# A change to a kernel

A Trainium2 kernel in Tile for eight cores. Each change is traced through the code before it is run; then its result is given, and at the end why.

## The reference

~~~python
import numpy as np
import jax
import jax.numpy as jnp
def _softmax(x, axis=-1):
    return jax.nn.softmax(x, axis=axis)
def _gelu(x):
    return jax.nn.gelu(x, approximate=True)
def _silu(x):
    return jax.nn.silu(x)
def _sigmoid(x):
    return jax.nn.sigmoid(x)
def _layernorm(x, axis=-1, eps=1e-05):
    m = jnp.mean(x, axis=axis, keepdims=True)
    v = jnp.var(x, axis=axis, keepdims=True)
    return (x - m) / jnp.sqrt(v + eps)
def _scatter_add(tgt, idx, src, axis=0):
    return tgt.at[idx].add(src)
def _segment_sum(src, seg, n):
    return jax.ops.segment_sum(src, seg, n)
kernel_name = 'mk_rec_standalone_d1_rec_r8_ec5f32'
def setup_float32(seed: int=0):
    np.random.seed(seed)
    _w = jnp.asarray
    def _rec_inputs():
        import jax
        import jax.numpy as jnp
        _rk = jax.random.key(0)
        r_x0 = jax.random.bernoulli(jax.random.fold_in(_rk, 1), 1e-05, (1024, 12500)).astype(jnp.float32)
        r_x1 = jax.random.bernoulli(jax.random.fold_in(_rk, 2), 2e-05, (1024, 6250)).astype(jnp.float32)
        r_x2 = jax.random.bernoulli(jax.random.fold_in(_rk, 3), 5e-05, (1024, 2500)).astype(jnp.float32)
        r_x3 = jax.random.bernoulli(jax.random.fold_in(_rk, 4), 0.0001, (1024, 1250)).astype(jnp.float32)
        r_x4 = jax.random.bernoulli(jax.random.fold_in(_rk, 5), 0.0002, (1024, 625)).astype(jnp.float32)
        r_x5 = jax.random.bernoulli(jax.random.fold_in(_rk, 6), 0.0005, (1024, 250)).astype(jnp.float32)
        r_x6 = jax.random.bernoulli(jax.random.fold_in(_rk, 7), 0.001, (1024, 1000)).astype(jnp.float32)
        r_x7 = jax.random.bernoulli(jax.random.fold_in(_rk, 8), 0.002, (1024, 500)).astype(jnp.float32)
        r_x8 = jax.random.bernoulli(jax.random.fold_in(_rk, 9), 0.005, (1024, 200)).astype(jnp.float32)
        r_x9 = jax.random.bernoulli(jax.random.fold_in(_rk, 10), 0.01, (1024, 100)).astype(jnp.float32)
        return (r_x0, r_x1, r_x2, r_x3, r_x4, r_x5, r_x6, r_x7, r_x8, r_x9)
    r_x0, r_x1, r_x2, r_x3, r_x4, r_x5, r_x6, r_x7, r_x8, r_x9 = _rec_inputs()
    def _L0_rec_setup():
        import jax, jax.numpy as jnp
        import numpy as np
        VOCABS = [12500, 6250, 2500, 1250, 625, 250, 1000, 500, 200, 100]
        BATCH = 1024
        EMB_DIM = 64
        key = jax.random.key(0)
        inp = {}
        for i, v in enumerate(VOCABS):
            key, k_idx, k_w = jax.random.split(key, 3)
            idx = jax.random.randint(k_idx, (BATCH,), 0, v)
            inp[f'x{i}'] = jax.nn.one_hot(idx, v, dtype=jnp.float32)
            inp[f'w{i}'] = jax.random.normal(k_w, (v, EMB_DIM), dtype=jnp.float32) * 0.05
        return inp
    _L0_rec_all = _L0_rec_setup()
    _L0_rec_in = {k: v for k, v in _L0_rec_all.items() if k in ('w0', 'w1', 'w2', 'w3', 'w4', 'w5', 'w6', 'w7', 'w8', 'w9')}
    del _L0_rec_all
    return {'r_x0': r_x0, 'r_x1': r_x1, 'r_x2': r_x2, 'r_x3': r_x3, 'r_x4': r_x4, 'r_x5': r_x5, 'r_x6': r_x6, 'r_x7': r_x7, 'r_x8': r_x8, 'r_x9': r_x9, 'L0_rec_w0': _L0_rec_in['w0'], 'L0_rec_w1': _L0_rec_in['w1'], 'L0_rec_w2': _L0_rec_in['w2'], 'L0_rec_w3': _L0_rec_in['w3'], 'L0_rec_w4': _L0_rec_in['w4'], 'L0_rec_w5': _L0_rec_in['w5'], 'L0_rec_w6': _L0_rec_in['w6'], 'L0_rec_w7': _L0_rec_in['w7'], 'L0_rec_w8': _L0_rec_in['w8'], 'L0_rec_w9': _L0_rec_in['w9']}
def reference_float32(r_x0, r_x1, r_x2, r_x3, r_x4, r_x5, r_x6, r_x7, r_x8, r_x9, L0_rec_w0, L0_rec_w1, L0_rec_w2, L0_rec_w3, L0_rec_w4, L0_rec_w5, L0_rec_w6, L0_rec_w7, L0_rec_w8, L0_rec_w9):
    import jax
    import jax.numpy as jnp
    def _L0_rec_ref(x0, x1, x2, x3, x4, x5, x6, x7, x8, x9, w0, w1, w2, w3, w4, w5, w6, w7, w8, w9):
        import jax, jax.numpy as jnp
        import numpy as np
        VOCABS = [12500, 6250, 2500, 1250, 625, 250, 1000, 500, 200, 100]
        BATCH = 1024
        EMB_DIM = 64
        xs = [x0, x1, x2, x3, x4, x5, x6, x7, x8, x9]
        ws = [w0, w1, w2, w3, w4, w5, w6, w7, w8, w9]
        embs = [jnp.dot(x, w) for x, w in zip(xs, ws)]
        emb_sum = embs[0]
        q_emb = jnp.dot(xs[0] ** 2, ws[0] ** 2)
        for i in range(1, len(xs)):
            emb_sum = emb_sum + embs[i]
            q_emb = q_emb + jnp.dot(xs[i] ** 2, ws[i] ** 2)
        fm_ans = 0.5 * (emb_sum ** 2 - q_emb)
        return jnp.concatenate([fm_ans] + embs, axis=-1)
    y = _L0_rec_ref(r_x0, r_x1, r_x2, r_x3, r_x4, r_x5, r_x6, r_x7, r_x8, r_x9, L0_rec_w0, L0_rec_w1, L0_rec_w2, L0_rec_w3, L0_rec_w4, L0_rec_w5, L0_rec_w6, L0_rec_w7, L0_rec_w8, L0_rec_w9)
    return y
_drawn_inputs = setup_float32
def setup_float32(seed=0):
    import zlib
    import numpy as np
    out = dict(_drawn_inputs(seed))
    spreads = {}
    factors = {}
    for name, (base, spread) in spreads.items():
        noise = np.random.default_rng([zlib.crc32(name.encode()), seed]).standard_normal(out[name].shape)
        drawn = base * np.exp(spread * noise) if base else spread * noise
        out[name] = jnp.asarray(drawn.astype(out[name].dtype))
    for name, factor in factors.items():
        out[name] = (out[name] * factor).astype(out[name].dtype)
    return out
def setup_inputs():
    return {k: jnp.asarray(v).astype(jnp.bfloat16) for k, v in setup_float32(0).items()}
def reference(**inputs):
    out = reference_float32(**{k: v.astype(jnp.float32) for k, v in inputs.items()})
    return jax.tree.map(lambda v: v.astype(jnp.bfloat16), out)
~~~

## The kernel

This version passes the check below.

~~~python
import math
import numpy as np
from concourse import bass, mybir
from concourse.libnrt import PhysicalAddress, get_dma_mask_from_physical, logical_to_physical_core_id
BF = mybir.dt.bfloat16
F32 = mybir.dt.float32
U32 = mybir.dt.uint32
ET = mybir.EngineType
ACTF = mybir.ActivationFunctionType
ALU = mybir.AluOpType
V = [12500, 6250, 2500, 1250, 625, 250, 1000, 500, 200, 100]
NH = 8
XW = 896
NXT = 4
NPS = 3
ROLE = [0, 6, 7, 1, 2, 3, 4, 5]
END = 1000
def input_shard_spec():
    return {}
class Part:
    def __init__(self, table, off, g0, starts, width, lo=0, hi=None):
        self.t, self.off, self.g0, self.starts, self.width = table, off, g0, starts, width
        self.lo, self.hi = lo, hi
def plan(role):
    if role == 0:
        segs = [(0, 5), (320, 5)]
        parts = [(0, 0, 0, [9940 + 640 * g for g in range(4)], 640)]
    elif role <= 5:
        segs = [(0, 4), (256, 4), (512, 5)]
        base, wd, t = {1: (0, 828, 0), 2: (3312, 828, 0), 3: (6624, 829, 0), 4: (0, 782, 1), 5: (3122, 782, 1)}[role]
        parts = [(t, 0, 0, [base + wd * g for g in range(4)], wd)]
    elif role == 6:
        segs = [(0, 5), (320, 5), (640, 4)]
        parts = [
            (2, 0, 0, [0, 620, 1240, 1860], 640),
            (7, 640, 0, [0, 248], 256),
            (8, 640, 2, [0], 256),
            (9, 640, 3, [0], 100),
        ]
    else:
        segs = [(0, 5), (320, 5), (640, 4)]
        parts = [
            (3, 0, 0, [0, 310, 620, 930], 320),
            (4, 320, 0, [0, 310], 320),
            (5, 320, 2, [0], 256),
            (6, 640, 0, [0, 248, 496, 744], 256),
        ]
    return segs, parts
SLOTS = {
    6: [(2, [(0, 0, 128), (1, 0, 128)]), (7, [(2, 0, 64)]), (8, [(2, 64, 32)]), (9, [(2, 96, 32)])],
    7: [(3, [(0, 0, 128)]), (4, [(1, 0, 64)]), (5, [(1, 64, 32)]), (6, [(2, 0, 128)])],
}
SENDS = {6: [(0, 1, 192), (1, 3, 512)], 7: [(0, 4, 256)]}
def x_loads(role, h):
    segs, parts = plan(role)
    out = []
    for t, off, g0, starts, wd in parts:
        stride = starts[1] - starts[0] if len(starts) > 1 else 0
        groups = [(g0, starts, wd)]
        if h == NH - 1 and starts[-1] + wd > V[t]:
            groups = [(g0, starts[:-1], wd)] if len(starts) > 1 else []
            groups.append((g0 + len(starts) - 1, starts[-1:], V[t] - starts[-1]))
        for gg, ss, ww in groups:
            mine = [i for i, (c, n) in enumerate(segs) if c < off + ww and off < c + 64 * n]
            cuts = [[i] for i in mine]
            if role == 6 and 0 < h < NH - 1:
                cuts = [mine]
            for cut in cuts:
                a = max(off, segs[cut[0]][0])
                c, n = segs[cut[-1]]
                b = min(off + ww, c + 64 * n)
                out.append((cut, t, a, gg, len(ss), stride, ss[0] + a - off, b - a))
    return out
def x_pads(role, h):
    segs, _ = plan(role)
    width = segs[-1][0] + 64 * segs[-1][1]
    holes = []
    for g in range(4):
        cov = sorted((a, a + wd) for _, _, a, gg, ng, _, _, wd in x_loads(role, h) if gg <= g < gg + ng)
        at = 0
        for a, b in cov + [(width, width)]:
            if a > at:
                holes.append([g, 1, at, a])
            at = max(at, b)
    if {(a, b) for _, _, a, b in holes} and all((0, 1) and sum(1 for q in holes if q[2:] == p[2:]) == 4 for p in holes):
        return [[0, 4, a, b] for a, b in sorted({(a, b) for _, _, a, b in holes})]
    return holes
def w_plan(role):
    segs, parts = plan(role)
    loads, zeroed, masks = [], set(), {}
    for t, off, g0, starts, wd in parts:
        for si, (c, n) in enumerate(segs):
            if not (c < off + wd and off < c + 64 * n):
                continue
            run, lo = 2 * n, c - off
            d = starts[1] - starts[0] if len(starts) > 1 else 0
            full = [g for g, s in enumerate(starts) if s + lo + 32 * run <= V[t]]
            if len(starts) < 4 or len(full) < len(starts):
                zeroed.add(si)
            if full:
                loads.append((si, 32 * g0, 32 * len(full), t, starts[0] + lo, d, len(full), run))
            for g in range(len(full), len(starts)):
                first = starts[g] + lo
                rows = V[t] - first
                p = 32 * (g0 + g)
                if rows >= run:
                    loads.append((si, p, rows // run, t, first, 0, 1, run))
                if rows % run:
                    loads.append((si, p + rows // run, 1, t, first + rows // run * run, 0, 1, rows % run))
            for g in range(1, len(starts)):
                dup = max(0, min(starts[g - 1] + wd, V[t]) - starts[g] - lo)
                assert dup % run == 0
                if dup:
                    masks.setdefault(si, []).append((32 * (g0 + g), dup // run))
    return loads, zeroed, masks
def phys_of(logical, node):
    return PhysicalAddress.from_phys(logical_to_physical_core_id(logical, node, trn_type="TRN2"), node_id=node)
class Track:
    def __init__(self, engines, sems):
        self.e, self.s = engines, sems
        self.n = {k: 0 for k in engines}
        self.seen = {k: {} for k in engines}
        self.wr, self.rd = {}, {}
    def wait(self, eng, token, **kw):
        sem, val, name = token
        if self.seen[eng].get(name, 0) < val:
            self.e[eng].wait_ge(sem, val, **kw)
            self.seen[eng][name] = val
    def mark(self, key, token):
        self.wr.setdefault(key, []).append(token)
    def need(self, eng, reads, writes, strict=False):
        toks = []
        for k in reads:
            toks += self.wr.get(k, [])
        for k in writes:
            toks += [t for t in self.wr.get(k, []) + self.rd.get(k, []) if strict or t[2] != eng]
        best = {}
        for t in toks:
            if t[2] == eng == "pe":
                continue
            if t[1] > best.get(t[2], (None, 0, None))[1]:
                best[t[2]] = t
        for t in best.values():
            self.wait(eng, t)
    def op(self, eng, fn, reads=(), writes=(), more=False):
        self.need(eng, reads, writes)
        inst = fn()
        self.n[eng] += 1
        inst.then_inc(self.s[eng], 1)
        tok = (self.s[eng], self.n[eng], eng)
        for k in writes:
            if more:
                self.wr.setdefault(k, []).append(tok)
            else:
                self.wr[k] = [tok]
                self.rd[k] = []
        for k in reads:
            self.rd.setdefault(k, []).append(tok)
        return tok
    def close(self):
        for k, e in self.e.items():
            left = END - self.n[k]
            assert left > 0
            e.drain().then_inc(self.s[k], left)
def kernel(tc, ins, outs):
    nc = tc.nc
    xs = [ins[f"r_x{i}"] for i in range(10)]
    ws = [ins[f"L0_rec_w{i}"] for i in range(10)]
    out = outs[0]
    eye_dram = nc.inline_tensor(np.eye(128).astype(mybir.dt.np(BF)), name="eyes")
    def dram(t, offset, pattern):
        return bass.AP(t.tensor if hasattr(t, "tensor") else t, offset, pattern)
    import contextlib
    with contextlib.ExitStack() as st:
        pool = st.enter_context(tc.sbuf_pool(name="sb", bufs=1))
        pps = st.enter_context(tc.psum_pool(name="pps", bufs=1))
        x = [pool.tile([128, 4 * XW], BF, name=f"x{h}") for h in range(NH)]
        w = pool.tile([128, 14 * 128], BF, name="w")
        wm = pool.tile([128, 3 * 640], BF, name="wm")
        msk = pool.tile([128, 4], F32, name="msk")
        dummy = pool.tile([128, 256], BF, name="dummy")
        w2 = pool.tile([128, 14 * 128], BF, name="wsq")
        xt = [pool.tile([128, 14 * 128], F32, name=f"xt{i}") for i in range(NXT)]
        x2 = [pool.tile([128, 14 * 256], BF, name=f"xsq{i}") for i in range(NXT)]
        eye = pool.tile([128, 128], BF, name="eye")
        raw = [pool.tile([128, 384], BF, name=f"raw{b}") for b in range(NH)]
        stg = [pool.tile([128, 896], BF, name=f"stg{b}") for b in range(NH)]
        ot = [pool.tile([128, 704], BF, name=f"ot{b}") for b in range(NH)]
        tq = [pool.tile([128, 192], F32, name=f"tq{i}") for i in range(2)]
        ps = [pps.tile([128, 1024], F32, name=f"ps{i}") for i in range(NPS)]
        red = pps.tile([128, 1024], F32, name="red")
        E = {"sp": nc.sync, "act": nc.scalar, "pool": nc.gpsimd, "dve": nc.vector, "pe": nc.tensor}
        S = {k: tc.alloc_semaphore(f"s_{k}", fresh=True) for k in E}
        sx = {(h, s): tc.alloc_semaphore(f"sx{h}_{s}", fresh=True) for h in range(NH) for s in range(3)}
        sw = [tc.alloc_semaphore(f"sw{s}", fresh=True) for s in range(3)]
        swp = [tc.alloc_semaphore(f"swp{s}", fresh=True) for s in range(3)]
        se = tc.alloc_semaphore("se", fresh=True)
        ssend = tc.alloc_semaphore("ssend", fresh=True)
        srecv = [tc.alloc_semaphore(f"srecv{b}", fresh=True) for b in range(NH)]
        everything = [t[:] for t in [*x, w, wm, msk, dummy, w2, *xt, *x2, eye, *raw, *stg, *tq, *ps, red]]
        done = {(S[k], END): list(everything) for k in E}
        with tc.tile_critical(name="all", done=done):
            for arm in nc.switch_core_id(engines=list(E.values()), n=256):
                rank = arm.logical % 8
                role = ROLE[rank]
                T = Track(E, S)
                segs, _ = plan(role)
                ns = len(segs)
                j0s = [sum(n for _, n in segs[:i]) for i in range(ns)]
                slots = SLOTS.get(role, [(None, [(i, 0, 128) for i in range(ns)])])
                nsl = len(slots)
                loads, zeroed, masks = w_plan(role)
                wcount = [[0, 0, 0], [0, 0, 0]]
                def wcols(si, rows):
                    a = j0s[si] * 128
                    return slice(a, a + rows * 64)
                for si in sorted(zeroed):
                    sl = wcols(si, 2 * segs[si][1])
                    T.op("pool", lambda: nc.gpsimd.memset(w[:, sl].bitcast(U32), 0), writes=[("w", si)])
                def load_w(l, eng):
                    si, p0, np_, t, row, d, ng, rows = l
                    T.need(eng, [], [("w", si)] if si in zeroed else [], strict=True)
                    T.e[eng].dma_start(
                        out=w[p0 : p0 + np_, wcols(si, rows)],
                        in_=dram(ws[t], row * 64, [[d * 64, ng], [rows * 64, np_ // ng], [1, rows * 64]]),
                    ).then_inc((swp if eng == "pool" else sw)[si], 16)
                    wcount[eng == "pool"][si] += 16
                split = (len(loads) + 2) // 2 if role >= 6 else len(loads)
                for l in loads[:split]:
                    load_w(l, "act")
                ahead = 4
                def pad(h, eng):
                    for g, ng, a, b in x_pads(role, h):
                        p0, np_ = 32 * g, 32 * ng
                        if a % 2:
                            v = x[h][:].rearrange("p (k c) -> p k c", k=4)[p0 : p0 + np_, :, a : a + 1]
                            T.op(eng, lambda: T.e[eng].memset(v, 0.0), writes=[("xp", h)], more=True)
                            a += 1
                        if b > a:
                            v = x[h][:].bitcast(U32).rearrange("p (k c) -> p k c", k=4)[p0 : p0 + np_, :, a // 2 : b // 2]
                            T.op(eng, lambda: T.e[eng].memset(v, 0), writes=[("xp", h)], more=True)
                order = []
                def load_x(h):
                    T.need("sp", [("xp", h)], [])
                    x3 = x[h][:].rearrange("p (k c) -> p k c", k=4)
                    loads_h = x_loads(role, h)
                    for first in sorted({cut[0] for cut, *_ in loads_h}):
                        if len(order) >= ahead:
                            T.wait("sp", order[-ahead])
                        sem, name, n = sx[h, first], f"sx{h}_{first}", 0
                        for cut, t, a, g0, ng, d, c, wd in loads_h:
                            if cut[0] == first:
                                nc.sync.dma_start(
                                    out=x3[32 * g0 : 32 * (g0 + ng), :, a : a + wd],
                                    in_=dram(xs[t], h * 128 * V[t] + c, [[d, ng], [V[t], 128], [1, wd]]),
                                ).then_inc(sem, 16)
                                n += 16
                                segs_here = cut
                        order.append((sem, n, name))
                        for s in segs_here:
                            T.wr[("x", h, s)] = [order[-1]] + T.wr.get(("xp", h), [])
                T.op("dve", lambda: nc.vector.memset(dummy[:].bitcast(U32), 0), writes=["dummy"])
                def warm():
                    for i in range(15):
                        m = nc.tensor.matmul(red[:, 0:256], lhsT=dummy[:, 0:128], rhs=dummy[:], start=True, stop=True)
                    return m
                T.op("pe", warm, reads=["dummy"], writes=["r0"])
                pad(0, "dve")
                pad(1, "dve")
                if masks:
                    T.op("dve", lambda: nc.vector.memset(msk[:], 1.0), writes=["msk"])
                    T.need("dve", ["msk"], [])
                    for si, drops in masks.items():
                        for p0, np_ in drops:
                            T.op("dve", lambda: nc.vector.memset(msk[p0 : p0 + np_, si : si + 1], 0.0), writes=["msk"], more=True)
                if role >= 6:
                    T.op("pool", lambda: nc.gpsimd.memset(wm[:].bitcast(U32), 0), writes=["wm"])
                    T.wait("pool", (S["pool"], T.n["pool"], "pool"))
                for h in range(NH):
                    if h > 1:
                        pad(h, "pool" if role >= 6 and h % 2 == 0 else "dve")
                    load_x(h)
                    if h == 0:
                        for l in loads[split:]:
                            load_w(l, "pool")
                if role >= 6:
                    T.wait("pool", (S["pool"], T.n["pool"], "pool"))
                if rank == 0:
                    nc.scalar.dma_start(out=eye[:], in_=eye_dram[:, :]).then_inc(se, 16)
                    T.wr["eye"] = [(se, 16, "se")]
                for si in range(ns):
                    T.wr[("w", si)] = [(sw[si], wcount[0][si], f"sw{si}"), (swp[si], wcount[1][si], f"swp{si}")]
                if role == 5:
                    T.op("dve", lambda: nc.vector.memset(w[0:1, wcols(0, 6)], 0.0), writes=[("w", 0)], more=True)
                for si in range(ns):
                    sl = wcols(si, 2 * segs[si][1])
                    m = dict(scale=msk[:, si : si + 1]) if si in masks else {}
                    T.op("act", lambda: nc.scalar.activation(out=w2[:, sl], in_=w[:, sl], func=ACTF.Square, **m), reads=[("w", si), "msk"], writes=[("w2", si)])
                def mask_mul(o, si, p0, np_):
                    i = w[p0 : p0 + np_, wcols(si, 2 * segs[si][1])]
                    if si in masks:
                        return nc.vector.tensor_scalar(out=o, in0=i, scalar1=msk[p0 : p0 + np_, si : si + 1], scalar2=None, op0=ALU.mult)
                    return nc.vector.tensor_copy(out=o, in_=i)
                masked = {}
                for i, (_, pieces) in enumerate(slots):
                    if pieces[0][2] < 128:
                        masked[i] = 640 * len(masked)
                shared = {slots[i][1][0][0] for i in masked}
                def mask_weights(s):
                    if s in masks and s not in shared:
                        T.op("dve", lambda: mask_mul(w[:, wcols(s, 2 * segs[s][1])], s, 0, 128), reads=[("w2", s), "msk"], writes=[("w", s)], more=True)
                    for i, at in masked.items():
                        if slots[i][1][0][0] != s:
                            continue
                        ((_, p0, np_),) = slots[i][1]
                        n = 128 * segs[s][1]
                        o = wm[p0 : p0 + np_, at : at + n]
                        T.op("dve", lambda: mask_mul(o, s, p0, np_), reads=[("w", s), "msk"], writes=["wm"], more=True)
                def transpose(h, s):
                    c, n = segs[s]
                    src = x[h][:].bitcast(F32).rearrange("p (k c) -> p k c", k=4)[:, :, c // 2 : c // 2 + 32 * n]
                    src = src.rearrange("p k (r j) -> p j k r", r=32)
                    dst = xt[h % NXT][:, j0s[s] * 128 : (j0s[s] + n) * 128]
                    T.op("dve", lambda: nc.vector.transpose(out=dst, in_=src), reads=[("x", h, s)], writes=[("xt", h % NXT, s)])
                def square(h, s, eng, a, b, part):
                    lo = j0s[s] * 256
                    o = x2[h % NXT][:, lo + a : lo + b]
                    i = xt[h % NXT][:].bitcast(BF)[:, lo + a : lo + b]
                    fn = {
                        "act": lambda: nc.scalar.activation(out=o, in_=i, func=ACTF.Square),
                        "dve": lambda: nc.vector.tensor_tensor(out=o, in0=i, in1=i, op=ALU.mult),
                        "pool": lambda: nc.gpsimd.tensor_tensor(out=o, in0=i, in1=i, op=ALU.mult),
                    }[eng]
                    T.op(eng, fn, reads=[("xt", h % NXT, s)], writes=[("x2", h % NXT, s, part)])
                def view(t, s):
                    return t.rearrange("p (j r two) -> p j r two", two=2, r=128)
                started = {}
                def products(h, which):
                    p = ps[h % NPS]
                    xv = view(xt[h % NXT][:].bitcast(BF), 0)
                    for s in which:
                        for i, (_, pieces) in enumerate(slots):
                            if s not in [q[0] for q in pieces]:
                                continue
                            o = p[:, 512 - 64 * (nsl - i) : 512 - 64 * (nsl - i) + 64]
                            total = sum(2 * segs[q][1] for q, _, _ in pieces)
                            def go():
                                at = started.get((h, i), 0)
                                for j in range(j0s[s], j0s[s] + segs[s][1]):
                                    for par in range(2):
                                        c = (j - j0s[s] if i in masked else j) * 128 + par * 64
                                        m = nc.tensor.matmul(
                                            o,
                                            lhsT=xv[:, j, :, par],
                                            rhs=wm[:, masked[i] + c : masked[i] + c + 64] if i in masked else w[:, c : c + 64],
                                            start=at == 0,
                                            stop=at == total - 1,
                                        )
                                        at += 1
                                started[h, i] = at
                                return m
                            T.op(
                                "pe", go, reads=[("xt", h % NXT, s), "wm" if i in masked else ("w", s)],
                                writes=[("ps", h % NPS)], more=any(k[0] == h for k in started),
                            )
                def squares(h, order):
                    p = ps[h % NPS]
                    xv = view(x2[h % NXT][:], 0)
                    total = sum(2 * n for _, n in segs)
                    at = 0
                    for s in order:
                        def go():
                            nonlocal at
                            for j in range(j0s[s], j0s[s] + segs[s][1]):
                                for par in range(2):
                                    m = nc.tensor.matmul(
                                        p[:, 512:576],
                                        lhsT=xv[:, j, :, par],
                                        rhs=w2[:, j * 128 + par * 64 : j * 128 + par * 64 + 64],
                                        start=at == 0,
                                        stop=at == total - 1,
                                    )
                                    at += 1
                            return m
                        T.op(
                            "pe", go,
                            reads=[("x2", h % NXT, s, q) for q in range(2)] + [("w2", s)],
                            writes=[("ps", h % NPS)], more=True,
                        )
                def finish_step(h):
                    n = 64 * (nsl + 1)
                    src = ps[h % NPS][:, 576 - n : 576]
                    if rank == 0:
                        T.op("act", lambda: nc.scalar.activation(out=stg[h][:, 0:128], in_=src, func=ACTF.Copy), reads=[("ps", h % NPS)], writes=[("stg", h)])
                    else:
                        T.op("act", lambda: nc.scalar.activation(out=raw[h][:, 0:n], in_=src, func=ACTF.Copy), reads=[("ps", h % NPS)], writes=[("raw", h)])
                root = phys_of(arm.logical - rank, arm.node_id_4)
                def mask_from(phys):
                    return get_dma_mask_from_physical(phys % 128, root.phys)
                def ndma(r):
                    return bin(mask_from(phys_of(arm.logical - rank + r, arm.node_id_4).phys)).count("1")
                nsent = 0
                def send(h):
                    nonlocal nsent
                    T.need("pool", [("raw", h)], [])
                    mask = mask_from(int(arm))
                    def go(o, i):
                        nonlocal nsent
                        nc.gpsimd.remote_dma(o, i, srecv[h], ssend, root.pnc, root.rid, mask)
                        nsent += bin(mask).count("1")
                    if role < 6:
                        go(stg[h][:, role * 128 : role * 128 + 128], raw[h][:, 0:128])
                    else:
                        for s0, n, col in SENDS[role]:
                            go(ot[h][:, col : col + 64 * n], raw[h][:, 64 * s0 : 64 * (s0 + n)])
                        q = 768 + 64 * (role - 6)
                        go(stg[h][:, q : q + 64], raw[h][:, 64 * nsl : 64 * nsl + 64])
                def reduce_block(b):
                    t, sg, o = tq[b % 2], stg[b], ot[b]
                    final = b == NH - 1
                    keys = ["r0", "r1"] if final else [f"r{b % 2}"]
                    T.need("pe", [("stg", b), "eye"], keys)
                    total = sum(ndma(r) * (1 + len(SENDS.get(ROLE[r], []))) for r in range(1, 8))
                    nc.tensor.wait_ge(srecv[b], total, synchronizes=[nc.tensor.lower_ap(sg[:]), nc.tensor.lower_ap(o[:])])
                    def acc(c0, srcs):
                        for i, m in enumerate(srcs):
                            r = nc.tensor.matmul(red[:, c0 : c0 + m.shape[-1]], lhsT=eye[:], rhs=m, start=i == 0, stop=i == len(srcs) - 1)
                        return r
                    tab = [o[:, 192 + 64 * i : 256 + 64 * i] for i in range(8)]
                    both = [sg[:, 128 * r : 128 * r + 128] for r in range(6)]
                    own = [m[:, 0:64] for m in both]
                    qs = [m[:, 64:128] for m in both] + [sg[:, 768:832], sg[:, 832:896]]
                    if final:
                        def sums():
                            acc(0, own + tab)
                            return acc(64, qs)
                        def big():
                            acc(512, own[:4])
                            return acc(576, own[4:])
                        T.op("pe", sums, writes=["r0"])
                        T.op("pe", big, writes=["r1"])
                        T.op("act", lambda: nc.scalar.activation(out=t[:, 128:192], in_=red[:, 0:64], func=ACTF.Square, scale=math.sqrt(0.5)), reads=["r0"], writes=[("tq", b % 2)])
                        f = T.op("dve", lambda: nc.vector.scalar_tensor_tensor(
                            out=o[:, 0:64], in0=red[:, 64:128], scalar=-0.5, in1=t[:, 128:192], op0=ALU.mult, op1=ALU.add,
                        ), reads=["r0", ("tq", b % 2)], writes=[("of", b)])
                        e = T.op("act", lambda: nc.scalar.activation(out=o[:, 64:192], in_=red[:, 512:640], func=ACTF.Copy), reads=["r1"], writes=[("oe", b)])
                    else:
                        c0 = 512 * (b % 2)
                        def sums():
                            acc(c0, both[:4])
                            acc(c0 + 128, both[4:])
                            acc(c0 + 256, tab)
                            return acc(c0 + 320, qs[6:])
                        T.op("pe", sums, writes=keys)
                        R = red[:, c0 : c0 + 384].rearrange("p (c e) -> p c e", c=3)
                        T.op("dve", lambda: nc.vector.tensor_reduce(out=t[:, 0:128], in_=R.rearrange("p c e -> p e c"), op=ALU.add, axis=mybir.AxisListType.X), reads=keys, writes=[("tq", b % 2)])
                        e = T.op("act", lambda: nc.scalar.activation(out=o[:, 64:192].rearrange("p (c e) -> p c e", c=2), in_=R[:, 0:2, 0:64], func=ACTF.Copy), reads=keys + [("tq", b % 2)], writes=[("oe", b)])
                        T.op("dve", lambda: nc.vector.scalar_tensor_tensor(
                            out=t[:, 128:192], in0=t[:, 0:64], scalar=0.5, in1=t[:, 0:64], op0=ALU.mult, op1=ALU.mult,
                        ), reads=[("tq", b % 2)], writes=[("tq2", b % 2)])
                        f = T.op("dve", lambda: nc.vector.scalar_tensor_tensor(
                            out=o[:, 0:64], in0=t[:, 64:128], scalar=-0.5, in1=t[:, 128:192], op0=ALU.mult, op1=ALU.add,
                        ), reads=[("tq2", b % 2)], writes=[("of", b)])
                    done[(S["act"], e[1])] = [ot[b][:]]
                    done[(S["dve"], f[1])] = [ot[b][:]]
                for h in range(NH):
                    last = h == NH - 1
                    cut = {0: 768, 6: 1024, 7: 1024}.get(role, 768)
                    width = [256 * n for _, n in segs]
                    def prepare(s):
                        transpose(h, s)
                        if h == 0:
                            mask_weights(s)
                    prepare(0)
                    square(h, 0, "pool", 0, min(cut, width[0]), 0)
                    prepare(1)
                    square(h, 0, "dve", cut, width[0], 1)
                    square(h, 1, "act", 0, width[1], 0)
                    products(h, [0])
                    if h:
                        squares(h - 1, [1, 0, 2][:ns] if ns == 3 else [1, 0])
                        finish_step(h - 1)
                        if rank:
                            send(h - 1)
                    if ns == 3:
                        products(h, [1])
                        prepare(2)
                        half = width[2] // 2 if last else 0
                        if last:
                            square(h, 2, "dve", 0, half, 1)
                        square(h, 2, "act", half, width[2], 0)
                    products(h, [ns - 1])
                    if rank == 0 and h in (5, 6, 7):
                        reduce_block(h - 5)
                squares(NH - 1, [1, 0, 2] if ns == 3 else [1, 0])
                finish_step(NH - 1)
                if rank:
                    send(NH - 1)
                    nc.gpsimd.wait_ge(ssend, nsent)
                else:
                    for b in range(3, NH):
                        reduce_block(b)
                T.close()
        for arm in tc.SwitchCoreId([ET.SP], n=256):
            if arm.logical % 8 == 0:
                for b in range(NH):
                    nc.sync.dma_start(
                        out=dram(out, 128 * b * 704, [[704, 4], [4 * 704, 32], [1, 704]]), in_=ot[b][:]
                    )
~~~

## The check

Each version is built for the chip and then run in the instruction-level simulator with its race detector on. The run must end, and the outputs must be finite and agree with the reference within bounds. A version can fail by a data race, a semaphore race, a deadlock, NaN or inf, wrong values, a read of memory that it has not written, or a refusal by the build. The simulator fills memory that was never written with NaN and refuses most reads of bytes that still belong to an earlier tile. Tile gives a tile its slot at its first write; tiles of one tag take their slots in the order in which the code first writes them, while other ready work may be reordered; a deadlock over slots is found when the kernel is built. The race detector takes semaphore waits and drains, with what follows from them, as order. Queue order serves between TensorE's matmuls and transposes, except in the row-tile case below; on another engine it does not order a compute instruction's write after an earlier compute instruction's read, whatever the distance. It also counts as data races, when nothing orders them, two engines on one PSUM bank and 32-partition quadrant, reads included; two matmuls from different row tiles of one tiling mode into one bank and quadrant; and two Pool instructions in which different Q7 cores both read or both write the same 16 partitions, the cores being counted from each operand's start partition. A wait on an engine's compute instruction covers its earlier compute instructions. Most reads of SBUF or PSUM bytes last written under another tensor's name are refused, padding included.

## Change 1, to the kernel above

~~~diff
--- before.py
+++ after.py
@@ -32,10 +32,9 @@
     elif role == 6:
         segs = [(0, 5), (320, 5), (640, 4)]
         parts = [
-            (2, 0, 0, [0, 620, 1240, 1860], 640),
+            (2, 0, 0, [0, 625, 1250, 1875], 625),
             (7, 640, 0, [0, 248], 256),
             (8, 640, 2, [0], 256),
-            (9, 640, 3, [0], 100),
         ]
     else:
         segs = [(0, 5), (320, 5), (640, 4)]
@@ -43,14 +42,15 @@
             (3, 0, 0, [0, 310, 620, 930], 320),
             (4, 320, 0, [0, 310], 320),
             (5, 320, 2, [0], 256),
+            (9, 320, 3, [0], 100),
             (6, 640, 0, [0, 248, 496, 744], 256),
         ]
     return segs, parts
 SLOTS = {
-    6: [(2, [(0, 0, 128), (1, 0, 128)]), (7, [(2, 0, 64)]), (8, [(2, 64, 32)]), (9, [(2, 96, 32)])],
-    7: [(3, [(0, 0, 128)]), (4, [(1, 0, 64)]), (5, [(1, 64, 32)]), (6, [(2, 0, 128)])],
+    6: [(2, [(0, 0, 128), (1, 0, 128)]), (7, [(2, 0, 64)]), (8, [(2, 64, 32)])],
+    7: [(3, [(0, 0, 128)]), (4, [(1, 0, 64)]), (5, [(1, 64, 32)]), (6, [(2, 0, 128)]), (9, [(1, 96, 32)])],
 }
-SENDS = {6: [(0, 1, 192), (1, 3, 512)], 7: [(0, 4, 256)]}
+SENDS = {6: [(0, 1, 192), (1, 2, 512)], 7: [(0, 4, 256), (4, 1, 640)]}
 def x_loads(role, h):
     segs, parts = plan(role)
     out = []
@@ -416,7 +416,7 @@
                         q = 768 + 64 * (role - 6)
                         go(stg[h][:, q : q + 64], raw[h][:, 64 * nsl : 64 * nsl + 64])
                 def reduce_block(b):
-                    t, sg, o = tq[b % 2], stg[b], ot[b]
+                    sg, o = stg[b], ot[b]
                     final = b == NH - 1
                     keys = ["r0", "r1"] if final else [f"r{b % 2}"]
                     T.need("pe", [("stg", b), "eye"], keys)
@@ -439,11 +439,6 @@
                             return acc(576, own[4:])
                         T.op("pe", sums, writes=["r0"])
                         T.op("pe", big, writes=["r1"])
-                        T.op("act", lambda: nc.scalar.activation(out=t[:, 128:192], in_=red[:, 0:64], func=ACTF.Square, scale=math.sqrt(0.5)), reads=["r0"], writes=[("tq", b % 2)])
-                        f = T.op("dve", lambda: nc.vector.scalar_tensor_tensor(
-                            out=o[:, 0:64], in0=red[:, 64:128], scalar=-0.5, in1=t[:, 128:192], op0=ALU.mult, op1=ALU.add,
-                        ), reads=["r0", ("tq", b % 2)], writes=[("of", b)])
-                        e = T.op("act", lambda: nc.scalar.activation(out=o[:, 64:192], in_=red[:, 512:640], func=ACTF.Copy), reads=["r1"], writes=[("oe", b)])
                     else:
                         c0 = 512 * (b % 2)
                         def sums():
@@ -452,6 +447,17 @@
                             acc(c0 + 256, tab)
                             return acc(c0 + 320, qs[6:])
                         T.op("pe", sums, writes=keys)
+                    return lambda: reduce_rest(b, keys)
+                def reduce_rest(b, keys):
+                    t, sg, o = tq[b % 2], stg[b], ot[b]
+                    if b == NH - 1:
+                        T.op("act", lambda: nc.scalar.activation(out=t[:, 128:192], in_=red[:, 0:64], func=ACTF.Square, scale=math.sqrt(0.5)), reads=["r0"], writes=[("tq", b % 2)])
+                        f = T.op("dve", lambda: nc.vector.scalar_tensor_tensor(
+                            out=o[:, 0:64], in0=red[:, 64:128], scalar=-0.5, in1=t[:, 128:192], op0=ALU.mult, op1=ALU.add,
+                        ), reads=["r0", ("tq", b % 2)], writes=[("of", b)])
+                        e = T.op("act", lambda: nc.scalar.activation(out=o[:, 64:192], in_=red[:, 512:640], func=ACTF.Copy), reads=["r1"], writes=[("oe", b)])
+                    else:
+                        c0 = 512 * (b % 2)
                         R = red[:, c0 : c0 + 384].rearrange("p (c e) -> p c e", c=3)
                         T.op("dve", lambda: nc.vector.tensor_reduce(out=t[:, 0:128], in_=R.rearrange("p c e -> p e c"), op=ALU.add, axis=mybir.AxisListType.X), reads=keys, writes=[("tq", b % 2)])
                         e = T.op("act", lambda: nc.scalar.activation(out=o[:, 64:192].rearrange("p (c e) -> p c e", c=2), in_=R[:, 0:2, 0:64], func=ACTF.Copy), reads=keys + [("tq", b % 2)], writes=[("oe", b)])
@@ -463,6 +469,7 @@
                         ), reads=[("tq2", b % 2)], writes=[("of", b)])
                     done[(S["act"], e[1])] = [ot[b][:]]
                     done[(S["dve"], f[1])] = [ot[b][:]]
+                rest = []
                 for h in range(NH):
                     last = h == NH - 1
                     cut = {0: 768, 6: 1024, 7: 1024}.get(role, 768)
@@ -490,16 +497,20 @@
                             square(h, 2, "dve", 0, half, 1)
                         square(h, 2, "act", half, width[2], 0)
                     products(h, [ns - 1])
-                    if rank == 0 and h in (5, 6, 7):
-                        reduce_block(h - 5)
+                    while rest:
+                        rest.pop(0)()
+                    if rank == 0 and h >= 6:
+                        rest.append(reduce_block(h - 6))
                 squares(NH - 1, [1, 0, 2] if ns == 3 else [1, 0])
                 finish_step(NH - 1)
                 if rank:
                     send(NH - 1)
                     nc.gpsimd.wait_ge(ssend, nsent)
                 else:
-                    for b in range(3, NH):
-                        reduce_block(b)
+                    for b in range(2, NH):
+                        rest.append(reduce_block(b))
+                        rest.pop(0)()
+                    rest.pop(0)()
                 T.close()
         for arm in tc.SwitchCoreId([ET.SP], n=256):
             if arm.logical % 8 == 0:
~~~

### Trace

1. Hunks in order.
 - Role 6 `plan`: table 2 goes to starts `[0, 625, 1250, 1875]`, width 625; table 9 leaves group 3. Touches `x`, `w`, pads and masks.
 - Role 7 `plan`: table 9 enters segment 1, group 3, columns 320 to 420.
 - `SLOTS`/`SENDS`: role 6 has 3 slots, role 7 has 5; touches `wm`, `ps` columns, `raw`, remote writes to `ot`, and the `srecv` total.
 - `reduce_block` keeps only the waits and matmuls into `red` (keys r0, r1) and returns a lambda; `reduce_rest` holds the DVE and ACT readers of `red`.
 - The h loop starts reduction at h = 6 and defers the rest by one step; the tail loop does the same from b = 2.

2. Role 6 x columns. `x_loads` gives one load of columns 0 to 625 for 0 < h < 7, and 0–320 plus 320–625 for h = 0 and 7. 1875 + 625 = 2500 = V[2], so nothing is clipped and no DRAM read runs out. Are columns 625 to 639 ever unwritten? For h = 0, `x_pads` gives `[g, 1, 625, 640]` for g = 0..2 and `[3, 1, 625, 896]` for g = 3, so the four-way merge does not apply. In `pad`, a = 625 is odd: a bf16 memset of column 625, then words 313 up. All holes are written, and `T.need("sp", [("xp", h)], [])` puts the DMA after them. Closed.

3. Pool cores. Pads for h = 2, 4, 6 run on Pool over 32 partitions at 32g, so Q7 cores 0 and 1 write each group. Does that clash with 128-partition memsets, where core 6 writes partition 96? `T.wait("pool", (S["pool"], T.n["pool"], "pool"))` follows the `wm` memset and again follows the load loop, fencing both sides. Among the pads each group always has the same cores. Closed.

4. Role 6 weights. Segment 0: run 10, 1875 + 320 fits, all groups full. Segment 1: lo = 320; groups 0..2 full (1250 + 640 = 1890); group 3 is not (2515 > 2500), so segment 1 is zeroed and gets 30 partitions at 96 plus 5 rows at partition 126. Both loads wait for the memset by `T.need`, which lists `("w", si)` as a write. Groups 0..2 also load 15 rows belonging to the next group: double counted? The matching x columns 625–639 are the zeros of step 2, so they add nothing. The duplicate count is 625 - 625 = 0, so table 2 needs no mask. Table 7 still gives 8 rows, divisible by run 8.

5. Role 7. Table 9: 100 rows, run 10, ten partitions at 96; pads cover 576–640 for g = 2 and 420–640 for g = 3. `masked` becomes {1: 0, 2: 640, 4: 1280}; 1280 + 640 = 1920 = 3·640, the width of `wm`. The output of slot i is at 512 - 64(5 - i): 192 to 512, one bank. Each slot's group closes before another in that bank starts; role 6's slot 0 spans two `products` calls with only `squares` of another `ps` tile between. `raw` needs 64·6 = 384 columns, exactly its width. Does slot 4 land right? `(4, 1, 640)` sends raw 256–320 to ot 640–704, which is table 9; role 6 sends slots 1 and 2 to 512–640. The squares go from raw column 64·nsl. The `srecv` total uses `len(SENDS...)`, now 2 for both roles, as are the sends. Closed.

6. Reduction, first trips on rank 0. h = 6: `rest` is empty, then `reduce_block(0)` writes r0 (columns 0–384, bank 0). h = 7: rest(0) is issued and registers its readers of r0; then `reduce_block(1)` writes r1 (bank 1). The tail starts with rest = [1]. b = 2: `reduce_block(2)` does `T.need("pe", ..., keys)` on r0, waiting for rest(0)'s DVE and ACT tokens; then rest(1) is issued. Middle, b = 5: `reduce_block(5)` needs r1, whose readers in rest(3) were issued at b = 4; then rest(4). While banks alternate, each deferred reader precedes the next write to its bank.

7. Last trip, b = 7. At b = 6, `reduce_block(6)` wrote r0 and rest(5) was issued, leaving rest = [6]. Now `reduce_block(7)` runs before `rest.pop(0)()`. It is final, with `keys = ["r0", "r1"]`: does anything hold it off r0 until block 6 has been read? When `sums` of b = 6 was traced, `self.rd[k] = []` emptied r0's reader list, and rest(6) has not been issued. The wr token of r0 is PE's own, skipped by `if strict or t[2] != eng`. So no wait exists for block 6's readers; the r1 wait covers rest(5) only.

8. What is then written: `acc(0, own + tab)` overwrites `red[:, 0:64]` and `acc(64, qs)` overwrites `red[:, 64:128]`, both from block 7. The Trainium skill states that matmuls start and complete in program order and that PSUM writes land in issue order, so block 6's chunk 0 is gone. Chunks 1 and 2 (128–384) keep block 6's data, since `start` clears bits, not data.

9. Is it a race rather than a settled wrong value? rest(6) is traced after `sums` of b = 7, so `reads=keys` finds `self.wr["r0"] = [tok]` with the token of block 7's `sums`. DVE's `tensor_reduce` and ACT's copy wait for that token, hence read after the overwrite on every schedule. `big` then writes bank 1, columns 512–640, a different bank. ACT's copy follows DVE's reduce through `("tq", b % 2)`, and rest(7)'s ACT Square follows on ACT. Every pair on bank 0 is ordered, and the semaphores can all be reached: PE waits for nothing in rest(6), so no deadlock.

10. The effect on block 6: `ot[6][:, 64:128]` takes `red[:, 0:64]`, which is block 7's sum over all ten tables, in place of table 0's embedding. `t` mixes block 7's sums and squares into block 6's, so columns 0–64 are wrong too. All values are finite and written under `red`. Block 7 itself comes out right.

11. Weighing. The re-planned roles, pads, slots and sends close at the lines named. The final block's matmuls into r0 before the deferred readers of block 6 are certain on every schedule, and the tracker orders those readers behind the overwrite. The forecast is a complete run with finite but wrong values in output rows 768 to 895.

Verdict before the run: it gives wrong values (chance of passing: 3 in 100).

### Result

The version gave wrong values.

~~~text
AssertionError: relative error 3.591038e-01 > 2e-2
assert 0.35910381031353106 < 0.02
~~~

## Trying a fix

Steps 7 to 10 found this fault; they account for relative error 3.591038e-01 against 2e-2. The deferral in the tail set it off. Block 6's `reduce_rest` must be issued before `reduce_block(NH - 1)`, so that `T.need` on r0 has readers to wait for.

~~~diff
--- before.py
+++ after.py
@@ -508,8 +508,9 @@
                     nc.gpsimd.wait_ge(ssend, nsent)
                 else:
-                    for b in range(2, NH):
+                    for b in range(2, NH - 1):
                         rest.append(reduce_block(b))
                         rest.pop(0)()
                     rest.pop(0)()
+                    reduce_block(NH - 1)()
                 T.close()
         for arm in tc.SwitchCoreId([ET.SP], n=256):
~~~

After b = 6 the list holds only block 6's rest. It is now issued first, so block 7's matmuls wait for its DVE and ACT readers of r0, and r1's readers are older. Every block is still reduced once, and blocks 0 to 5 stay deferred. No wait is circular, and no space is added. The remaining risk is a small wrong value in the re-planned roles 6 and 7, which block 6's error could hide; their columns and rows add up. Chance of passing: 93 in 100.

The patched version passed the check.

The run confirms that issuing block 6's rest before `reduce_block(NH - 1)` is enough in the simulator (not run on a chip). It cures the fault and gives up only block 6's deferral; the re-planned roles stay and passed with it, though no run tested them alone. By the code, a pop before `reduce_block(NH - 1)` inside the loop would serve as well if the last `rest.pop(0)()` after the loop were dropped, since the list would be empty there; that form was not run. "they account for relative error 3.591038e-01": steps 7 to 10 name the wrong columns and compute no size.

## Why change 1 failed

The deciding rule is in the code: `T.need` waits only for tokens already registered, and `self.rd[k] = []` empties a key's readers at each full write. In the first kernel `reduce_block` issued a block's readers before it returned, so block 7's matmuls found them. A chip would be harmed too: the Trainium skill's PSUM page says PSUM writes land in issue order, and the semaphores place the reads after them.

The trace in hindsight. The forecast was right, and by the real cause. Step 7 decided it, by listing which rest was still pending at b = 7 and finding r0's reader list empty; step 9 separated wrong values from a race.

Step 10 named the columns, and their size fits. Table variances are proportional to 0.125 six times and 1 four times, 4.75 in all. If the error is a ratio of norms and columns 0 to 64, whose values are small, are left out, table 0's columns of one block in eight give (4.75 + 0.125)/(8 · 4.75) = 0.128, whose root is 0.358. The closings of steps 2 to 5 fit the patched version's pass, since it keeps those hunks and its outputs agree within bounds.

To carry over. When a change defers the readers of an alternating buffer by one trip, check the last trip separately if it takes both buffers: the tracker protects only readers already issued, and later ones are quietly ordered behind the overwrite.
